# A change to a kernel

A Trainium2 kernel in Tile. Each change is traced through the code before it is run; then its result is given, and at the end why.

## The inputs

From the reference program:

~~~python
kernel_name = 'mk_conv_preact_d2_conv_nchw128_261b6a'
~~~

The reference program's inputs, by name, type and shape:

~~~text
x: float32 [8, 128, 128, 128]
L0_conv_temp_f: float32 [8, 1, 1]
L0_conv_w1: float32 [8, 128, 1, 1]
L0_conv_b1: float32 [8]
L0_conv_bn_gamma: float32 [8]
L0_conv_bn_beta: float32 [8]
L0_conv_bn_mean: float32 [8]
L0_conv_bn_var: float32 [8]
L0_conv_w2: float32 [128, 8, 1, 1]
L0_conv_b2: float32 [128]
L0_conv_projf_w: float32 [128, 256, 1, 1]
L0_conv_temp_s: float32 [8, 1, 1]
L0_conv_q1_w: float32 [128, 128, 1, 1]
L0_conv_q1_b: float32 [128]
L0_conv_k1_w: float32 [128, 128, 1, 1]
L0_conv_k1_b: float32 [128]
L0_conv_v1_w: float32 [128, 128, 1, 1]
L0_conv_v1_b: float32 [128]
L0_conv_q3_w: float32 [64, 2, 3, 3]
L0_conv_q5_w: float32 [64, 2, 5, 5]
L0_conv_k3_w: float32 [64, 2, 3, 3]
L0_conv_k5_w: float32 [64, 2, 5, 5]
L0_conv_v3_w: float32 [64, 2, 3, 3]
L0_conv_v5_w: float32 [64, 2, 5, 5]
L0_conv_c3_w: float32 [64, 2, 3, 3]
L0_conv_c5_w: float32 [64, 2, 5, 5]
L0_conv_projs_w: float32 [128, 256, 1, 1]
L1_conv_W_in: float32 [128, 512]
L1_conv_conv_w: float32 [256, 4]
L1_conv_conv_b: float32 [256]
L1_conv_W_xproj: float32 [256, 40]
L1_conv_W_dt: float32 [8, 256]
L1_conv_b_dt: float32 [256]
L1_conv_A_log: float32 [256, 16]
L1_conv_D_param: float32 [256]
L1_conv_W_out: float32 [256, 128]
~~~

## The kernel

This version passes the check below. Parts that the changes do not touch are left out, as marked.

~~~python
from contextlib import ExitStack
import numpy as np
import concourse.bass as bass
import concourse.tile as tile
from concourse import mybir
from concourse._compat import with_exitstack
F32 = mybir.dt.float32
AF = mybir.ActivationFunctionType
ALU = mybir.AluOpType
AX = mybir.AxisListType
PSUM = bass.MemoryType.PSUM
DRAM = bass.MemoryType.DRAM
B, C, H, W = 8, 128, 128, 128
HW = H * W
NH, HD = 8, 16
NG = C // 2
NK = C // 16
NU = 65
DI, DS, DR = 256, 16, 8
NORM_EPS = 1e-5
L2_EPS = 1e-12
GR = 33
PL = GR * GR
T = 512
_CONSTS = [
# ... lines 26 to 57 left out
    sel = np.zeros((128, 2, 4, 128))
# ... lines 59 to 69 left out
_WPACK = ["q", "k", "v", "pf1", "pf2", "ps1", "ps2"]
def _layout(a):
# ... lines 72 to 99 left out
    wx = np.zeros((128, 2, 128), np.float32)
# ... lines 101 to 104 left out
    o["gath"] = np.tile(np.eye(32, dtype=np.float32), (4, 1))
# ... lines 106 to 110 left out
class InOrder:
    def __init__(self, tc, engine):
        self.tc, self.engine, self.last = tc, engine, None
    def __getattr__(self, name):
        method = getattr(self.engine, name)
        def call(*args, **kwargs):
            made = method(*args, **kwargs)
            if self.last is not None:
                after = mybir.DependencyInfo(mybir.DependencyClass.NoSync, mybir.DependencyReason.DATA)
                self.tc.add_manual_dep(made.ins, self.last, after, reason="in order")
            self.last = made.ins.name
            return made
        return call
@with_exitstack
def tile_kernel(ctx: ExitStack, tc: tile.TileContext, I: dict, out: bass.AP):
    nc = tc.nc
    dram = ctx.enter_context(tc.tile_pool(name="dram", bufs=1, space=DRAM))
    last = ctx.enter_context(tc.tile_pool(name="last", bufs=1))
    layer0 = ctx.enter_context(ExitStack())
    keep = layer0.enter_context(tc.tile_pool(name="keep", bufs=1))
    def scratch(name, shape):
        return dram.tile(shape, F32, name=name)
    XN = scratch("XN", [B, C, HW])
    XR = scratch("XR", [B, C, HW])
    PQKVX = [scratch(f"P{n}", [B, C, 16, PL]) for n in "qkvx"]
    R1 = scratch("R1", [B, NK, HW])
    OFL = scratch("OFL", [B, C, HW])
    VS = scratch("VS", [B, NG, 128, 256])
    LS = scratch("LS", [B, NG, 128, 256])
    X1 = scratch("X1", [B, C, HW])
    cst = keep.tile([128, len(_CONSTS) * 128], F32, name="cst")
    nc.sync.dma_start(cst, I["consts"])
    def const(name, n=1):
        i = _CONSTS.index(name)
        return cst[:, i * 128 : (i + n) * 128]
    eye = const("ident")
    wp = keep.tile([128, len(_WPACK) * 128 + NK], F32, name="wp")
    nc.scalar.dma_start(wp, I["wpack"])
    def weight(name):
        i = _WPACK.index(name)
        return wp[:, i * 128 : (i + 1) * 128]
    w1T = wp[:, len(_WPACK) * 128 :]
    cvec = keep.tile([128, 5], F32, name="cvec")
    nc.scalar.dma_start(cvec, I["cvec"])
    eps = keep.tile([128, 1], F32, name="eps")
    nc.vector.memset(eps, NORM_EPS)
    rF = keep.tile([128, B], F32, name="rF")
    aS = keep.tile([128, B, HD], F32, name="aS")
    aF = keep.tile([128, B, 256], F32, name="aF")
    gn1 = last.tile([128, B, 2], F32, name="gn1")
    def group_norm(pool, psum, stats, scale, shift):
        mv = pool.tile([128, 2], F32, name="gn_mv")
        nc.vector.bn_aggr(mv, stats)
        gm = psum.tile([128, 512], F32, name="gn_gm", tag="ps")
        nc.tensor.matmul(gm[:, 0:1], lhsT=const("group4"), rhs=mv[:, 0:1], start=True, stop=True)
        d = pool.tile([128, 2], F32, name="gn_d")
        nc.vector.tensor_copy(d[:, 0:1], gm[:, 0:1])
        v = pool.tile([128, 1], F32, name="gn_v")
        nc.vector.tensor_tensor(d[:, 1:2], mv[:, 0:1], d[:, 0:1], ALU.subtract)
        nc.vector.scalar_tensor_tensor(v, d[:, 1:2], d[:, 1:2], mv[:, 1:2], ALU.mult, ALU.add)
        gv = psum.tile([128, 512], F32, name="gn_gv", tag="ps")
        nc.tensor.matmul(gv[:, 0:1], lhsT=const("group4"), rhs=v, start=True, stop=True)
        sd = pool.tile([128, 1], F32, name="gn_sd")
# ... lines 174 to 177 left out
    def attention(pool, psum, gram, r_row, r_col, temp):
        s = pool.tile([128, 128], F32, name="at_s")
        nc.vector.tensor_scalar(s, gram, r_row, None, ALU.mult)
        tp = psum.tile([128, 512], F32, name="at_t", tag="ps")
        nc.tensor.transpose(tp[:, :128], s, eye)
        a = pool.tile([128, 128], F32, name="at_a")
# ... lines 184 to 186 left out
        mx = pool.tile([128, 1], F32, name="at_m")
        nc.vector.tensor_reduce(mx, a, AX.X, ALU.max, negate=True)
        sm = pool.tile([128, 1], F32, name="at_sum")
        e = pool.tile([128, 128], F32, name="at_e")
        nc.scalar.activation(e, a, AF.Exp, bias=mx, accum_out=sm)
# ... lines 192 to 194 left out
    with tc.tile_pool(name="a_x", bufs=4) as xp_, tc.tile_pool(name="a_p", bufs=5) as pp_, tc.tile_pool(
        name="a_t", bufs=2
    ) as tp_, tc.tile_pool(name="a_s", bufs=2) as sp_, tc.tile_pool(name="a_ps", bufs=8, space=PSUM) as psum:
        XQ = HW // 4
        planes = {}
        for b in range(B):
            xts = [xp_.tile([128, XQ], F32, name="xt") for _ in range(4)]
            st = sp_.tile([128, 32, 6], F32, name="st")
# ... lines 203 to 206 left out
            ss = sp_.tile([128, 2], F32, name="ss")
            mv = group_norm(sp_, psum, st.rearrange("p a b -> p (a b)"), ss[:, 0:1], ss[:, 1:2])
            m = sp_.tile([128, 2], F32, name="m")
# ... lines 210 to 217 left out
            def group(R):
                q = min(R, 31) // 8
                if R == 8 * q:
                    nr = 9 if q == 3 else 8
                    for n in "qkvx":
                        t = planes[n] = pp_.tile([128, 4, 4, 9, GR], F32, name=f"p{n}", tag="planes")
# ... lines 224 to 238 left out
                for n in range(3):
                    ps = psum.tile([128, 4, W], F32, name="a_mm", tag="ps")
# ... lines 241 to 263 left out
            for i in range(HW // px):
# ... lines 265 to 277 left out
                r1 = tp_.tile([NK, px], F32, name="r1")
                for j in range(px // 512):
                    ps = psum.tile([128, 512], F32, name="a_mr", tag="ps")
# ... lines 281 to 286 left out
    with tc.tile_pool(name="b_x", bufs=1) as xp_, tc.tile_pool(name="b_g", bufs=1) as gp_, tc.tile_pool(
        name="b_w", bufs=3
    ) as wk, tc.tile_pool(name="b_s", bufs=2) as sp_, tc.tile_pool(name="b_ps", bufs=8, space=PSUM) as psum:
        xh = xp_.tile([128, C, W], F32, name="xh")
        w2 = gp_.tile([13 * (NK + 1), 13 * C], F32, name="w2")
        nc.sync.dma_start(w2, I["w2blk"])
        bn = gp_.tile([128, 5, NK], F32, name="bn")
        nc.sync.dma_start(bn.rearrange("p a k -> p (a k)"), I["bn"].partition_broadcast(128))
        bs = gp_.tile([128, 2, NK], F32, name="bs")
# ... lines 296 to 301 left out
        R = gp_.tile([128, NU, NK + 1], F32, name="R")
        nc.vector.memset(R, 1.0)
        tcm, cm, sm, sneg = const("tc"), const("cm"), const("sm"), const("sneg")
        for b in range(B):
# ... lines 306 to 308 left out
            r1h = sp_.tile([128, NK, W], F32, name="r1h")
            nc.scalar.dma_start(r1h, R1[b].rearrange("k (h w) -> h k w", w=W))
            for q in range(2):
                yp = psum.tile([128, 4, 128], F32, name="r_y", tag="ps")
                for k in range(4):
                    nc.tensor.matmul(yp[:, k, :], lhsT=r1h[:, 4 * q + k, :], rhs=tcm, start=True, stop=True)
                ys = wk.tile([128, 4, 128], F32, name="ys")
                nc.scalar.copy(ys, yp)
                rp = psum.tile([128, 512], F32, name="r_x", tag="ps")
# ... lines 318 to 326 left out
            G = gp_.tile([128, NU, C], F32, name="G")
            Gf = G.rearrange("p s c -> p (s c)")
            n13 = 13 * (NK + 1)
            for u in range(5):
                tp = psum.tile([128, 512], F32, name="r_t", tag="ps")
                nc.tensor.transpose(tp[:n13, :128], R[:, u * 13 : (u + 1) * 13, :].rearrange("p s k -> p (s k)"), eye)
                rt = wk.tile([n13, 128], F32, name="rt")
                nc.vector.tensor_copy(rt, tp[:n13, :128])
                for c0 in range(0, 13 * C, 512):
                    n = min(512, 13 * C - c0)
                    gp = psum.tile([128, 512], F32, name="r_g", tag="ps")
                    nc.tensor.matmul(gp[:, :n], lhsT=rt, rhs=w2[:, c0 : c0 + n], start=True, stop=True)
                    nc.scalar.activation(Gf[:, u * 13 * C + c0 : u * 13 * C + c0 + n], gp[:, :n], AF.Sigmoid)
            gram = psum.tile([128, 512], F32, name="f_gram", tag="ps")
            for d in (1, 0):
                xr = xp_.tile([128, C, 64], F32, name="xr")
# ... lines 343 to 351 left out
            fp = psum.tile([128, 512], F32, name="f_t", tag="ps")
# ... lines 353 to 356 left out
            def fft_y(g):
                yp = psum.tile([128, 4, 128], F32, name="x_y", tag="ps")
                for c in range(4):
                    nc.tensor.matmul(yp[:, c, :], lhsT=xh[:, 4 * g + c, :], rhs=tcm, start=True, stop=True)
                ys = wk.tile([128, 4, 128], F32, name="ys")
                nc.scalar.copy(ys, yp)
                live["y", g] = ys
            def fft_x(g):
                ys = live.pop(("y", g))
                xs = psum.tile([128, 4, 128], F32, name="x_x", tag="ps")
# ... lines 367 to 371 left out
                pr = wk.tile([128, 4, 128], F32, name="pr")
# ... lines 373 to 378 left out
            def fft_q(g):
                pr = live.pop(("p", g))
                qs = wk.tile([128, 2, 4, 128], F32, name="qs")
                for i in range(2):
                    qp = psum.tile([128, 2, 2, 128], F32, name="x_q", tag="ps")
# ... lines 384 to 394 left out
            def fft_o(g):
                qs = live.pop(("q", g))
                op = psum.tile([128, 4, 128], F32, name="x_o", tag="ps")
                nc.tensor.matmul(op, lhsT=const("a1"), rhs=qs[:, 0], start=True, stop=False)
                nc.tensor.matmul(op, lhsT=const("a2"), rhs=qs[:, 1], start=False, stop=True)
                if g % 2 == 0:
                    live["o"] = wk.tile([128, 8, 128], F32, name="ya")
                ya = live["o"]
                nc.scalar.activation(ya[:, 4 * (g % 2) : 4 * (g % 2) + 4, :], op, AF.Abs)
                if g % 2:
                    c0 = 4 * (g - 1)
                    nc.gpsimd.dma_start(OFL[b, c0 : c0 + 8].rearrange("c (h w) -> h c w", w=W), ya)
# ... lines 407 to 410 left out
    with tc.tile_pool(name="c_w", bufs=1) as cw_, tc.tile_pool(name="c_qk", bufs=1) as qkp, tc.tile_pool(
        name="c_x", bufs=3
    ) as srcp, tc.tile_pool(name="c_v", bufs=6) as vp_, tc.tile_pool(name="c_s", bufs=2) as sp_, tc.tile_pool(
        name="c_ps", bufs=6, space=PSUM
    ) as psum, tc.tile_pool(name="c_gr", bufs=1, space=PSUM) as gps_:
        taps = cw_.tile([128, NG // 4, 4, 4, 32], F32, name="taps")
# ... lines 417 to 422 left out
        def conv(b, cv, gq, use):
            src = srcp.tile([128, 2, PL], F32, name="src")
            for f in range(2):
                nc.sync.dma_start(src[:, f, :], PQKVX[cv][b + f, 8 * gq : 8 * gq + 8].rearrange("c n s -> (c n) s"))
            grid = src.rearrange("p f (i j) -> p f i j", j=GR)
            banks = [psum.tile([128, 2, 256], F32, name="c_mm", tag="ps") for _ in range(4)]
            for o in range(4):
                for r in range(4):
                    rs = slice(32 * r, 32 * r + 32)
                    for s in range(4):
                        y0, x0 = 8 * s + o // 2, o % 2
                        nc.tensor.matmul(
                            banks[r][32 * s : 32 * s + 32].rearrange("p f (i j) -> p f i j", j=32),
                            lhsT=taps[rs, gq, cv, o, :], rhs=grid[rs, :, y0 : y0 + 8, x0 : x0 + 32],
                            start=(o == 0), stop=(o == 3),
                        )
            for r in range(4):
                use(cv, 4 * gq + r, banks[r])
        def squares(cv, g, ps):
            for f in range(2):
                junk = sp_.tile([128, 256], F32, name="junk")
                nc.scalar.activation(junk, ps[:, f], AF.Square, accum_out=sq[:, f, cv, g : g + 1])
        def use_q(cv, g, ps):
            squares(cv, g, ps)
            nc.vector.tensor_scalar(qm[:, 0, g % HD], ps, ofkind[:, 0:1], None, ALU.mult)
            nc.vector.tensor_scalar(qm[:, 1, g % HD], ps, ofkind[:, 1:2], None, ALU.mult)
        def use_k(cv, g, ps):
            squares(cv, g, ps)
            nc.vector.tensor_copy(kk[:, g % HD], ps)
        def use_v(cv, g, ps):
            o = vp_.tile([128, 2, 256], F32, name="vst")
            if g % 2:
                nc.scalar.copy(o, ps)
            else:
                nc.vector.tensor_copy(o, ps)
            nc.scalar.dma_start((VS if cv == 2 else LS)[b : b + 2, g].rearrange("f p n -> p f n"), o)
        for b in range(0, B, 2):
            sq = sp_.tile([128, 2, 2, NG], F32, name="sq")
            at = gps_.tile([128, 2, 3, HD], F32, name="c_at")
            for blk in range(4):
                qm = qkp.tile([128, 2, HD, 2, 256], F32, name="qm")
                kk = qkp.tile([128, HD, 2, 256], F32, name="kk")
                for gq in range(4 * blk, 4 * blk + 4):
                    for cv, use in ((0, use_q), (2, use_v), (1, use_k)):
                        conv(b, cv, gq, use)
                for f in range(2):
                    gram = gps_.tile([128, HD], F32, name="c_gram")
                    for n in range(256):
                        j = n % 4
                        nc.tensor.matmul(
                            gram[32 * j : 32 * j + 32, :], lhsT=qm[:, :, :, f, n].rearrange("p a g -> p (a g)"),
                            rhs=kk[:, :, f, n], start=(n < 4), stop=(n >= 252),
                        )
                    gs = sp_.tile([128, HD], F32, name="gs")
                    nc.vector.tensor_copy(gs, gram)
                    js, gb = slice(32 * blk, 32 * blk + 32), slice(HD * blk, HD * blk + HD)
                    nc.tensor.matmul(at[js, f, 0], lhsT=sums4, rhs=gs, start=True, stop=True)
                    for n in range(2):
                        nc.tensor.matmul(at[js, f, 1 + n], lhsT=kinds, rhs=sq[:, f, n, gb], start=True, stop=True)
                for gq in range(4 * blk, 4 * blk + 4):
                    conv(b, 3, gq, use_v)
            for f in range(2):
                rn = sp_.tile([128, 2, HD], F32, name="rn")
                nc.scalar.activation(rn, at[:, f, 1:3], AF.Sqrt)
                nc.vector.tensor_scalar(rn, rn, L2_EPS, None, ALU.max)
                nc.vector.reciprocal(rn, rn)
                rq = sp_.tile([128, 1], F32, name="rq")
                nc.vector.tensor_tensor(rn[:, 0], rn[:, 0], same16, ALU.mult)
                nc.vector.tensor_reduce(rq, rn[:, 0], AX.X, ALU.add)
                a = sp_.tile([128, HD], F32, name="at_a")
                nc.vector.tensor_tensor(a, at[:, f, 0], rn[:, 1], ALU.mult)
                nc.vector.tensor_scalar(a, a, rq, cvec[:, 4:5], ALU.mult, ALU.mult)
                mx = sp_.tile([128, 1], F32, name="at_m")
                nc.vector.tensor_reduce(mx, a, AX.X, ALU.max, negate=True)
                sm = sp_.tile([128, 1], F32, name="at_sum")
                nc.scalar.activation(a, a, AF.Exp, bias=mx, accum_out=sm)
                nc.vector.reciprocal(sm, sm)
                nc.vector.tensor_scalar(aS[:, b + f, :], a, sm, None, ALU.mult)
    with tc.tile_pool(name="d_o", bufs=1) as op_, tc.tile_pool(name="d_v", bufs=2) as vp_, tc.tile_pool(
        name="d_k", bufs=3
    ) as kp, tc.tile_pool(
        name="d_w", bufs=3
    ) as wk, tc.tile_pool(name="d_s", bufs=2) as sp_, tc.tile_pool(name="d_ps", bufs=8, space=PSUM) as psum:
        RB = 4
        of = op_.tile([128, W, RB, H // RB], F32, name="of")
        for b in range(B):
            ab = sp_.tile([128, 128], F32, name="ab")
            nc.vector.tensor_tensor(
                ab.rearrange("p (a g) -> p a g", g=HD), const("blocks").rearrange("p (a g) -> p a g", g=HD),
                aS[:, b, :].unsqueeze(1).to_broadcast([128, NH, HD]), ALU.mult,
            )
            mp = psum.tile([128, 512], F32, name="d_m", tag="ps")
            nc.tensor.matmul(mp[:, :128], lhsT=ab, rhs=weight("ps1"), start=True, stop=True)
            mT = sp_.tile([128, 128], F32, name="mT")
            nc.vector.tensor_copy(mT, mp[:, :128])
            st = sp_.tile([128, 32, 6], F32, name="st")
            live = {}
            def mix(i):
                xn = kp.tile([128, RB, W], F32, name="d_xn")
                nc.sync.dma_start(xn.rearrange("p h w -> p (h w)"), XN[b, :, i * RB * W : (i + 1) * RB * W])
                ker = kp.tile([128, RB, 3, 128], F32, name="ker")
                nc.sync.dma_start(ker, I["ker"][:, i * RB : (i + 1) * RB])
                pq = wk.tile([128, RB, 256], F32, name="pq")
                for j in range(0, RB, 2):
                    ps = psum.tile([128, 2, 256], F32, name="d_a", tag="ps")
                    for r in range(2):
                        nc.tensor.matmul(ps[:, r, :], lhsT=xn[:, j + r, :], rhs=aF[:, b, :], start=True, stop=True)
                    nc.vector.tensor_copy(pq[:, j : j + 2, :], ps)
                live[i] = (pq, ker)
            def back(i):
                pq, ker = live.pop(i)
                sq = wk.tile([128, RB, 2, 128], F32, name="sq")
                for j in range(0, RB, 2):
                    ps = psum.tile([128, 2, 256], F32, name="d_b", tag="ps")
                    for r in range(2):
                        kr = ker[:, j + r].rearrange("p t m -> p (t m)")
                        nc.tensor.matmul(ps[:, r, :], lhsT=pq[:, j + r, 0:128], rhs=kr[:, 128:384], start=True, stop=False)
                        nc.tensor.matmul(ps[:, r, :], lhsT=pq[:, j + r, 128:256], rhs=kr[:, 0:256], start=False, stop=True)
                    nc.scalar.activation(sq[:, j : j + 2], ps.rearrange("p r (t m) -> p r t m", t=2), AF.Square)
                nc.gpsimd.tensor_tensor(sq[:, :, 0, :], sq[:, :, 0, :], sq[:, :, 1, :], ALU.add)
                nc.scalar.activation(
                    of[:, :, :, i].rearrange("p m e -> p e m"), sq[:, :, 0, :], AF.Sqrt
# ... lines 545 to 553 left out
            for i in range(HW // 512):
                px = slice(i * 512, (i + 1) * 512)
                ld = {}
                for name, frm in (("of", OFL), ("x", I["x"])):
                    ld[name] = wk.tile([128, 512], F32, name=f"d_{name}")
                    nc.sync.dma_start(ld[name], frm[b, :, px])
                if i % 4 == 0:
                    for name, frm in (("vs", VS), ("ls", LS)):
                        band[name] = vp_.tile([128, 16, 4, 32], F32, name=f"d_{name}")
# ... lines 563 to 570 left out
                ps = psum.tile([128, 512], F32, name="d_p", tag="ps")
                by4 = ps.rearrange("p (n j) -> p n j", j=32)
                nc.tensor.matmul(ps, lhsT=weight("pf2"), rhs=ld["of"], start=True, stop=False)
                nc.tensor.matmul(by4, lhsT=mT, rhs=ld["vs"], start=False, stop=False)
                nc.tensor.matmul(by4, lhsT=weight("ps2"), rhs=ld["ls"], start=False, stop=False)
                nc.tensor.matmul(ps, lhsT=weight("pf1"), rhs=off[:, px], start=False, stop=True)
                x1 = wk.tile([128, 512], F32, name="x1")
                nat = [t.rearrange("p (y j e) -> p y e j", y=4, e=4) for t in (x1, ld["x"])]
                nc.vector.tensor_tensor(nat[0], ps.rearrange("p (y e j) -> p y e j", y=4, e=4), nat[1], ALU.add)
                nc.vector.bn_stats(st[:, i, :], x1)
                nc.gpsimd.dma_start(X1[b, :, px], x1)
            group_norm(sp_, psum, st.rearrange("p a b -> p (a b)"), gn1[:, b, 0:1], gn1[:, b, 1:2])
    layer0.close()
    NCH = HW // T
    NQ, NM, NR, NBK = 4, 4, 32, DI // 32
    QR = 32
    with tc.tile_pool(name="e_c", bufs=1) as cp, tc.tile_pool(name="e_w", bufs=2) as wk, tc.tile_pool(
        name="e_h", bufs=3
    ) as hp, tc.tile_pool(name="e_d", bufs=3, space=DRAM) as dp, tc.tile_pool(
        name="e_y", bufs=1, space=PSUM
    ) as yps, tc.tile_pool(name="e_b", bufs=2, space=PSUM) as bps, tc.tile_pool(
        name="e_a", bufs=1, space=PSUM
    ) as hbp, tc.tile_pool(name="e_g", bufs=2, space=PSUM) as psum:
        sel = cp.tile([128, 2, NM, 128], F32, name="sel")
        nc.sync.dma_start(sel.rearrange("p a n d -> p (a n d)"), I["sel"])
        gath = cp.tile([128, NR], F32, name="gath")
        nc.sync.dma_start(gath, I["gath"])
        win = cp.tile([128, 2 * DI], F32, name="win")
        nc.sync.dma_start(win, I["win"])
        wx = cp.tile([128, 2, 128], F32, name="wx")
        nc.sync.dma_start(wx.rearrange("p a n -> p (a n)"), I["wx"])
        wdt = cp.tile([128, DI], F32, name="wdt")
        nc.sync.dma_start(wdt, I["wdt"])
        wout = cp.tile([128, 2, C], F32, name="wout")
        nc.sync.dma_start(wout.rearrange("p a c -> p (a c)"), I["wout"])
        dv = cp.tile([128, 6], F32, name="dv")
        nc.sync.dma_start(dv, I["dvec"])
        conv_b, b_dt, d_par = dv[:, 0:2], dv[:, 2:4], dv[:, 4:6]
        dg = cp.tile([128, 2, 128], F32, name="dg")
        nc.sync.dma_start(dg[:, 0, :], I["consts"][:, 0:128])
        nc.vector.tensor_scalar(dg[:, 1, :], dg[:, 0, :], d_par[:, 1:2], None, ALU.mult)
        nc.vector.tensor_scalar(dg[:, 0, :], dg[:, 0, :], d_par[:, 0:1], None, ALU.mult)
        A = cp.tile([128, NM, NBK], F32, name="A")
        nc.sync.dma_start(A.rearrange("p m k -> p (m k)"), I["alog"])
        nc.scalar.activation(A, A, AF.Exp)
        nc.vector.tensor_scalar(A, A, -1.0, None, ALU.mult)
        wf = cp.tile([128, 4, DI], F32, name="wf")
        nc.sync.dma_start(wf.rearrange("p a d -> p (a d)"), I["cw"].partition_broadcast(128))
        for k in range(4):
            nc.vector.tensor_tensor(wf[:, k, :], wf[:, k, :], win[:, 0:DI], ALU.mult)
        state = cp.tile([128, NM, NBK], F32, name="state")
        ch = {}
        total = B * NCH
        RT = T // W
        image = {}
        def load(i):
            b, k = divmod(i, NCH)
            xin = wk.tile([128, T], F32, name="xin", bufs=3)
            nc.sync.dma_start(xin, X1[b, :, k * T : (k + 1) * T])
            ch[i] = {"xin": xin}
        def rows_of(b, r0):
            t = wk.tile([128, W, QR], F32, name="acc")
            nc.sync.dma_start(t, X1[b].rearrange("c (w h) -> c w h", h=H)[:, :, r0 : r0 + QR])
            image[b, r0] = t
        pe, dve, act, gps = (InOrder(tc, e) for e in (nc.tensor, nc.vector, nc.scalar, nc.gpsimd))
        def spread(i, j, m):
            ps = (psum if j else bps).tile([128, T], F32, name="e_bc", tag="ps" if j else "bp")
            pe.matmul(ps, lhsT=sel[:, j, m, :], rhs=ch[i]["dbl"], start=True, stop=True)
            ch[i]["bc"[j], m] = ps
        def spread_c(i, m):
            t = wk.tile([128, T], F32, name="crep", bufs=4)
            act.copy(t, ch[i]["c", m])
            ch[i]["c", m] = t
        def repeat(i, what, h):
            t = wk.tile([128, 4, T], F32, name=f"{what}rep", bufs=4)
            d = ch[i][what + "d"][h]
            for q in range(NQ):
                nc.sync.dma_start(t[q * NR : (q + 1) * NR], d.rearrange("(k r) t -> r k t", r=NR))
            ch[i][what, h] = t
        def norm(i):
            b, k = divmod(i, NCH)
            c = ch[i]
            u = c["u"] = wk.tile([128, 3 + T], F32, name="u")
            act.activation(u[:, 3:], c["xin"], AF.Identity, bias=gn1[:, b, 1:2], scale=gn1[:, b, 0:1])
            if k:
                act.copy(u[:, 0:3], ch[i - 1]["u"][:, T : T + 3])
            else:
                gps.memset(u[:, 0:3], 0.0)
            c["xc"] = wk.tile([128, 2, T], F32, name="xc")
            c["sz"] = wk.tile([128, 2, T], F32, name="sz")
            c["dl"] = wk.tile([128, 2, T], F32, name="dl", bufs=1)
            c["du"] = wk.tile([128, 2, T], F32, name="du", bufs=1)
            c["dld"] = dp.tile([2, 128, T], F32, name="dld")
            c["dud"] = dp.tile([2, 128, T], F32, name="dud")
        def conv(i, h):
            c = ch[i]
            ps = c["xcp", h] = psum.tile([128, T], F32, name="e_xc", tag="ps")
            for t in range(4):
                pe.matmul(
                    ps, lhsT=wf[:, t, h * 128 : (h + 1) * 128], rhs=c["u"][:, t : t + T], start=(t == 0), stop=(t == 3)
                )
        def conv_act(i, h):
            c = ch[i]
            act.activation(c["xc"][:, h, :], c.pop(("xcp", h)), AF.Silu, bias=conv_b[:, h : h + 1])
        def gate(i, h):
            c = ch[i]
            ps = psum.tile([128, T], F32, name="e_z", tag="ps")
            pe.matmul(ps, lhsT=win[:, DI + h * 128 : DI + (h + 1) * 128], rhs=c["u"][:, 3:], start=True, stop=True)
            act.activation(c["sz"][:, h, :], ps, AF.Silu)
        def xproj(i):
            c = ch[i]
            ps = c["xp"] = psum.tile([128, T], F32, name="e_x", tag="ps")
            for h in range(2):
                pe.matmul(ps, lhsT=wx[:, h, :], rhs=c["xc"][:, h, :], start=(h == 0), stop=(h == 1))
        def xproj_act(i):
            c = ch[i]
            c["dbl"] = wk.tile([128, T], F32, name="dbl")
            act.copy(c["dbl"], c.pop("xp"))
        def step_size(i, h):
            c = ch[i]
            ps = c["dp", h] = psum.tile([128, T], F32, name="e_dt", tag="ps")
            pe.matmul(ps, lhsT=wdt[:, h * 128 : (h + 1) * 128], rhs=c["dbl"], start=True, stop=True)
        def step_size_act(i, h):
            c = ch[i]
            act.activation(c["dl"][:, h, :], c.pop(("dp", h)), AF.Softplus, bias=b_dt[:, h : h + 1])
        def drive(i):
            c = ch[i]
            gps.tensor_tensor(c["du"], c["dl"], c["xc"], ALU.mult)
            for what in ("dl", "du"):
                nc.sync.dma_start(c[what + "d"].rearrange("h p t -> p h t"), c[what])
                for h in range(2):
                    repeat(i, what, h)
        def gated(i):
            c = ch[i]
            c["yt"] = wk.tile([128, 2, T], F32, name="yt", bufs=1)
            dve.tensor_tensor(c["yt"], c.pop("y"), c["sz"], ALU.mult)
        def project(i):
            c = ch[i]
            ps = c["o"] = psum.tile([128, T], F32, name="e_o", tag="ps")
            for h in range(2):
                pe.matmul(ps, lhsT=wout[:, h, :], rhs=c["yt"][:, h, :], start=(h == 0), stop=(h == 1))
        def residual(i):
            b, k = divmod(i, NCH)
            r = k * RT % QR
            acc = image[b, k * RT - r]
            o = acc[:, :, r : r + RT].rearrange("p w h -> p h w")
            dve.tensor_tensor(o, ch[i].pop("o").rearrange("p (h w) -> p h w", w=W), o, ALU.add)
            if r + RT == QR:
                to = out[b].rearrange("c (w h) -> c w h", h=H)[:, :, k * RT - r : k * RT - r + QR]
                nc.scalar.dma_start(to, image.pop((b, k * RT - r)))
        def skip(i):
            c = ch[i]
            c["y"] = yps.tile([128, 2, T], F32, name="y")
            for h in range(2):
                for j in range(4):
                    js = slice(j * NR, (j + 1) * NR)
                    pe.matmul(
                        c["y"][js, h, :], lhsT=dg[:, h, js], rhs=c["xc"][:, h, :],
                        start=True, stop=False, skip_group_check=True,
                    )
        ST = 16
        def where(n):
            i, s = divmod(n, ST)
            return i, s // 4, s % 4
        dAs, hss, hcs = {}, {}, {}
        def decay(n):
            i, m, g = where(n)
            for j in range(2):
                kk = 2 * g + j
                dA = hp.tile([128, T], F32, name="dA", bufs=6)
                act.activation(dA, ch[i]["dl", g // 2][:, kk % 4, :], AF.Exp, scale=A[:, m, kk : kk + 1])
                dAs[n, j] = dA
        def scan(n):
            i, m, g = where(n)
            hb = hbp.tile([128, 2, T], F32, name="hb")
            du = ch[i]["du", g // 2][:, 2 * (g % 2) : 2 * (g % 2) + 2, :]
            dve.tensor_tensor(hb, ch[i]["b", m].unsqueeze(1).to_broadcast([128, 2, T]), du, ALU.mult)
            hs = hss[n] = hp.tile([128, 2, T], F32, name="hs")
            for j in range(2):
                h0 = state[:, m, 2 * g + j : 2 * g + j + 1] if i % NCH else 0.0
                dve.tensor_tensor_scan(hs[:, j, :], dAs.pop((n, j)), hb[:, j, :], h0, ALU.mult, ALU.add)
            hc = hcs[n] = hp.tile([128, 2, T], F32, name="hc", bufs=5)
            gps.tensor_tensor(hc, hs, ch[i]["c", m].unsqueeze(1).to_broadcast([128, 2, T]), ALU.mult)
        def keep_state(n):
            i, m, g = where(n)
            act.copy(state[:, m, 2 * g : 2 * g + 2], hss.pop(n)[:, :, T - 1])
        def add(n):
            i, m, g = where(n)
            for j in range(4):
                pe.matmul(
                    ch[i]["y"][j * NR : (j + 1) * NR, g // 2, :], lhsT=gath, rhs=hcs[n - 1 + j // 2][:, j % 2, :],
                    start=False, stop=(m == NM - 1), skip_group_check=True,
                )
            del hcs[n - 1], hcs[n]
        def prepare(i):
            return {
                0: [lambda: norm(i)],
                2: [lambda: conv(i, 0)],
                4: [lambda: conv(i, 1)],
                5: [lambda: conv_act(i, 0), lambda: conv_act(i, 1), lambda: gate(i, 0), lambda: gate(i, 1)],
                6: [lambda: xproj(i)],
                7: [lambda: xproj_act(i), lambda: step_size(i, 0), lambda: step_size(i, 1)],
                8: [lambda: step_size_act(i, 0), lambda: step_size_act(i, 1), lambda: drive(i)],
                12: [lambda: spread(i, 0, 0)],
                14: [lambda: spread(i, 1, 0), lambda: spread_c(i, 0)],
            }
        load(0)
        load(1)
        for fs in prepare(0).values():
            for f in fs:
                f()
        decay(0)
        decay(1)
        for n in range(total * ST):
            i, s = divmod(n, ST)
            b, k = divmod(i, NCH)
            if s == 0:
                if i + 2 < total:
                    load(i + 2)
                if k * RT % QR == 0:
                    rows_of(b, k * RT)
                ahead = prepare(i + 1) if i + 1 < total else {}
            if n:
                keep_state(n - 1)
            if n + 2 < total * ST:
                decay(n + 2)
            scan(n)
            if s % 4 == 0 and s < 12:
                spread(i, 0, s // 4 + 1)
            if s % 4 == 2 and s < 12:
                spread(i, 1, s // 4 + 1)
                spread_c(i, s // 4 + 1)
            if n and s % 2 == 0:
                add(n - 1)
            if s == 1:
                if i:
                    gated(i - 1)
                    project(i - 1)
                skip(i)
            if s == 3 and i:
                residual(i - 1)
            for f in ahead.get(s, ()):
                f()
        add(total * ST - 1)
        gated(total - 1)
        project(total - 1)
        residual(total - 1)
def kernel(**inputs):
    import concourse.bacc as bacc
    from concourse.bass_utils import run_bass_kernel_spmd
    nc = bacc.Bacc("TRN2", target_bir_lowering=False, num_devices=1)
    arrays, ins = {}, {}
    for name, a in _layout(inputs).items():
        arrays[f"in_{name}"] = a
        ins[name] = nc.dram_tensor(f"in_{name}", a.shape, mybir.dt.from_np(a.dtype), kind="ExternalInput").ap()
    out = nc.dram_tensor("out_0", (B, C, HW), F32, kind="ExternalOutput").ap()
    with tile.TileContext(nc) as tc:
        tile_kernel(tc, ins, out)
    r = run_bass_kernel_spmd(nc, [arrays], core_ids=[0])
    return r.results[0]["out_0"].reshape(B, C, H, W)
~~~

## The check

Each version is built for the chip and then run in the instruction-level simulator with its race detector on. The run must end, and the outputs must be finite and agree with the reference within bounds. A version can fail by a data race, a semaphore race, a deadlock, NaN or inf, wrong values, a read of memory that it has not written, or a refusal by the build. The simulator fills memory that was never written with NaN and refuses most reads of bytes that still belong to an earlier tile. Tile gives a tile its slot at its first write; tiles of one tag take their slots in the order in which the code first writes them, while other ready work may be reordered; a deadlock over slots is found when the kernel is built.

## Change 1, to the kernel above

~~~diff
--- before.py
+++ after.py
@@ -589,8 +589,8 @@
     ) as hp, tc.tile_pool(name="e_d", bufs=3, space=DRAM) as dp, tc.tile_pool(
         name="e_y", bufs=1, space=PSUM
     ) as yps, tc.tile_pool(name="e_b", bufs=2, space=PSUM) as bps, tc.tile_pool(
-        name="e_a", bufs=1, space=PSUM
-    ) as hbp, tc.tile_pool(name="e_g", bufs=2, space=PSUM) as psum:
+        name="e_a", bufs=2, space=PSUM
+    ) as hbp, tc.tile_pool(name="e_g", bufs=1, space=PSUM) as psum:
         sel = cp.tile([128, 2, NM, 128], F32, name="sel")
         nc.sync.dma_start(sel.rearrange("p a n d -> p (a n d)"), I["sel"])
         gath = cp.tile([128, NR], F32, name="gath")
@@ -625,7 +625,7 @@
         image = {}
         def load(i):
             b, k = divmod(i, NCH)
-            xin = wk.tile([128, T], F32, name="xin", bufs=3)
+            xin = wk.tile([128, T], F32, name="xin", bufs=2)
             nc.sync.dma_start(xin, X1[b, :, k * T : (k + 1) * T])
             ch[i] = {"xin": xin}
         def rows_of(b, r0):
@@ -633,20 +633,14 @@
             nc.sync.dma_start(t, X1[b].rearrange("c (w h) -> c w h", h=H)[:, :, r0 : r0 + QR])
             image[b, r0] = t
         pe, dve, act, gps = (InOrder(tc, e) for e in (nc.tensor, nc.vector, nc.scalar, nc.gpsimd))
-        def spread(i, j, m):
-            ps = (psum if j else bps).tile([128, T], F32, name="e_bc", tag="ps" if j else "bp")
-            pe.matmul(ps, lhsT=sel[:, j, m, :], rhs=ch[i]["dbl"], start=True, stop=True)
-            ch[i]["bc"[j], m] = ps
-        def spread_c(i, m):
-            t = wk.tile([128, T], F32, name="crep", bufs=4)
-            act.copy(t, ch[i]["c", m])
-            ch[i]["c", m] = t
-        def repeat(i, what, h):
-            t = wk.tile([128, 4, T], F32, name=f"{what}rep", bufs=4)
-            d = ch[i][what + "d"][h]
-            for q in range(NQ):
-                nc.sync.dma_start(t[q * NR : (q + 1) * NR], d.rearrange("(k r) t -> r k t", r=NR))
-            ch[i][what, h] = t
+        ST = 16
+        SHARED = (0, 2)
+        def where(n):
+            i, s = divmod(n, ST)
+            h, m, g = s // 8, s // 2 % 4, s % 2
+            return i, h, m, g, g == 1 and m in SHARED
+        def there(i):
+            return 0 <= i < total
         def norm(i):
             b, k = divmod(i, NCH)
             c = ch[i]
@@ -656,165 +650,205 @@
                 act.copy(u[:, 0:3], ch[i - 1]["u"][:, T : T + 3])
             else:
                 gps.memset(u[:, 0:3], 0.0)
-            c["xc"] = wk.tile([128, 2, T], F32, name="xc")
-            c["sz"] = wk.tile([128, 2, T], F32, name="sz")
-            c["dl"] = wk.tile([128, 2, T], F32, name="dl", bufs=1)
-            c["du"] = wk.tile([128, 2, T], F32, name="du", bufs=1)
-            c["dld"] = dp.tile([2, 128, T], F32, name="dld")
-            c["dud"] = dp.tile([2, 128, T], F32, name="dud")
+            c["xz"] = wk.tile([128, 4, T], F32, name="xz")
         def conv(i, h):
             c = ch[i]
-            ps = c["xcp", h] = psum.tile([128, T], F32, name="e_xc", tag="ps")
+            ps = psum.tile([128, T], F32, name="e_xc", tag="ps")
             for t in range(4):
                 pe.matmul(
                     ps, lhsT=wf[:, t, h * 128 : (h + 1) * 128], rhs=c["u"][:, t : t + T], start=(t == 0), stop=(t == 3)
                 )
-        def conv_act(i, h):
-            c = ch[i]
-            act.activation(c["xc"][:, h, :], c.pop(("xcp", h)), AF.Silu, bias=conv_b[:, h : h + 1])
+            act.activation(c["xz"][:, h, :], ps, AF.Identity, bias=conv_b[:, h : h + 1])
         def gate(i, h):
             c = ch[i]
             ps = psum.tile([128, T], F32, name="e_z", tag="ps")
             pe.matmul(ps, lhsT=win[:, DI + h * 128 : DI + (h + 1) * 128], rhs=c["u"][:, 3:], start=True, stop=True)
-            act.activation(c["sz"][:, h, :], ps, AF.Silu)
+            act.copy(c["xz"][:, 2 + h, :], ps)
+        def silu(i):
+            act.activation(ch[i]["xz"], ch[i]["xz"], AF.Silu)
         def xproj(i):
             c = ch[i]
-            ps = c["xp"] = psum.tile([128, T], F32, name="e_x", tag="ps")
+            ps = psum.tile([128, T], F32, name="e_x", tag="ps")
             for h in range(2):
-                pe.matmul(ps, lhsT=wx[:, h, :], rhs=c["xc"][:, h, :], start=(h == 0), stop=(h == 1))
-        def xproj_act(i):
-            c = ch[i]
+                pe.matmul(ps, lhsT=wx[:, h, :], rhs=c["xz"][:, h, :], start=(h == 0), stop=(h == 1))
             c["dbl"] = wk.tile([128, T], F32, name="dbl")
-            act.copy(c["dbl"], c.pop("xp"))
-        def step_size(i, h):
-            c = ch[i]
-            ps = c["dp", h] = psum.tile([128, T], F32, name="e_dt", tag="ps")
-            pe.matmul(ps, lhsT=wdt[:, h * 128 : (h + 1) * 128], rhs=c["dbl"], start=True, stop=True)
-        def step_size_act(i, h):
-            c = ch[i]
-            act.activation(c["dl"][:, h, :], c.pop(("dp", h)), AF.Softplus, bias=b_dt[:, h : h + 1])
+            act.copy(c["dbl"], ps)
+        def step_sizes(i):
+            c = ch[i]
+            c["dl"] = wk.tile([128, 2, T], F32, name="dl", bufs=1)
+            for h in range(2):
+                ps = psum.tile([128, T], F32, name="e_dt", tag="ps")
+                pe.matmul(ps, lhsT=wdt[:, h * 128 : (h + 1) * 128], rhs=c["dbl"], start=True, stop=True)
+                act.activation(c["dl"][:, h, :], ps, AF.Softplus, bias=b_dt[:, h : h + 1])
         def drive(i):
             c = ch[i]
-            gps.tensor_tensor(c["du"], c["dl"], c["xc"], ALU.mult)
+            c["du"] = wk.tile([128, 2, T], F32, name="du", bufs=1)
+            gps.tensor_tensor(c["du"], c["dl"], c["xz"][:, 0:2, :], ALU.mult)
+            d = {}
             for what in ("dl", "du"):
-                nc.sync.dma_start(c[what + "d"].rearrange("h p t -> p h t"), c[what])
-                for h in range(2):
-                    repeat(i, what, h)
+                d[what] = dp.tile([2, 128, T], F32, name=what + "d")
+                nc.sync.dma_start(d[what].rearrange("h p t -> p h t"), c.pop(what))
+            for h in range(2):
+                for what in ("dl", "du"):
+                    t = wk.tile([128, 4, T], F32, name=f"{what}rep", bufs=3)
+                    for q in range(NQ):
+                        nc.sync.dma_start(t[q * NR : (q + 1) * NR], d[what][h].rearrange("(k r) t -> r k t", r=NR))
+                    c[what, h] = t
+        def spread_b(i, h, m):
+            ps = bps.tile([128, T], F32, name="e_b", tag="bp")
+            pe.matmul(ps, lhsT=sel[:, 0, m, :], rhs=ch[i]["dbl"], start=True, stop=True)
+            ch[i]["b", h, m] = ps
+        def share_b(i, m):
+            t = ch[i]["bs", m] = wk.tile([128, T], F32, name="brep")
+            act.copy(t, ch[i]["b", 0, m])
+        def spread_c(i, m):
+            ps = psum.tile([128, T], F32, name="e_cs", tag="ps")
+            pe.matmul(ps, lhsT=sel[:, 1, m, :], rhs=ch[i]["dbl"], start=True, stop=True)
+            t = ch[i]["c", m] = wk.tile([128, T], F32, name="crep", bufs=4)
+            act.copy(t, ps)
+        dAs, hbs, hss, hcs = {}, {}, {}, {}
+        def decay(n):
+            i, h, m, g, shared = where(n)
+            if shared:
+                both = hbp.tile([128, 2, T], F32, name="dAp", tag="hb")
+            for j in range(2):
+                kk = 4 * h + 2 * g + j
+                dA = both[:, j, :] if shared else hp.tile([128, T], F32, name="dA", bufs=6)
+                act.activation(dA, ch[i]["dl", h][:, kk % 4, :], AF.Exp, scale=A[:, m, kk : kk + 1])
+                dAs[n, j] = dA
+        def product(n):
+            i, h, m, g, shared = where(n)
+            du = ch[i]["du", h][:, 2 * g : 2 * g + 2, :]
+            if shared:
+                hb = hp.tile([128, 2, T], F32, name="hbs", bufs=2)
+                gps.tensor_tensor(hb, ch[i]["bs", m].unsqueeze(1).to_broadcast([128, 2, T]), du, ALU.mult)
+            else:
+                hb = hbp.tile([128, 2, T], F32, name="hb", tag="hb")
+                dve.tensor_tensor(hb, ch[i]["b", h, m].unsqueeze(1).to_broadcast([128, 2, T]), du, ALU.mult)
+            hbs[n] = hb
+        def scan(n):
+            i, h, m, g, _ = where(n)
+            hb = hbs.pop(n)
+            hs = hss[n] = hp.tile([128, 2, T], F32, name="hs")
+            for j in range(2):
+                kk = 4 * h + 2 * g + j
+                h0 = state[:, m, kk : kk + 1] if i % NCH else 0.0
+                dve.tensor_tensor_scan(hs[:, j, :], dAs.pop((n, j)), hb[:, j, :], h0, ALU.mult, ALU.add)
+        def keep_state(n):
+            i, h, m, g, _ = where(n)
+            act.copy(state[:, m, 4 * h + 2 * g : 4 * h + 2 * g + 2], hss.pop(n)[:, :, T - 1])
+        def weigh(n):
+            i, h, m, g, _ = where(n)
+            hc = hcs[n] = hp.tile([128, 2, T], F32, name="hc", bufs=5)
+            gps.tensor_tensor(hc, hss[n], ch[i]["c", m].unsqueeze(1).to_broadcast([128, 2, T]), ALU.mult)
+        def skip(i, h):
+            c = ch[i]
+            c["y", h] = yps.tile([128, T], F32, name="y")
+            for j in range(4):
+                js = slice(j * NR, (j + 1) * NR)
+                pe.matmul(
+                    c["y", h][js, :], lhsT=dg[:, h, js], rhs=c["xz"][:, h, :], start=True, stop=False, skip_group_check=True
+                )
+        def add(n):
+            i, h, m, g, _ = where(n)
+            for j in range(4):
+                pe.matmul(
+                    ch[i]["y", h][j * NR : (j + 1) * NR, :], lhsT=gath, rhs=hcs[n + j // 2][:, j % 2, :],
+                    start=False, stop=(m == NM - 1), skip_group_check=True,
+                )
+            del hcs[n], hcs[n + 1]
+        def leave(i, h):
+            c = ch[i]
+            if h == 0:
+                c["ys"] = wk.tile([128, 2, T], F32, name="ys", bufs=1)
+            act.copy(c["ys"][:, h, :], c.pop(("y", h)))
         def gated(i):
             c = ch[i]
-            c["yt"] = wk.tile([128, 2, T], F32, name="yt", bufs=1)
-            dve.tensor_tensor(c["yt"], c.pop("y"), c["sz"], ALU.mult)
+            gps.tensor_tensor(c["ys"], c["ys"], c["xz"][:, 2:4, :], ALU.mult)
         def project(i):
             c = ch[i]
-            ps = c["o"] = psum.tile([128, T], F32, name="e_o", tag="ps")
+            ps = psum.tile([128, T], F32, name="e_o", tag="ps")
             for h in range(2):
-                pe.matmul(ps, lhsT=wout[:, h, :], rhs=c["yt"][:, h, :], start=(h == 0), stop=(h == 1))
+                pe.matmul(ps, lhsT=wout[:, h, :], rhs=c["ys"][:, h, :], start=(h == 0), stop=(h == 1))
+            c["eo"] = wk.tile([128, T], F32, name="eo", bufs=1)
+            act.copy(c["eo"], ps)
         def residual(i):
             b, k = divmod(i, NCH)
             r = k * RT % QR
             acc = image[b, k * RT - r]
             o = acc[:, :, r : r + RT].rearrange("p w h -> p h w")
-            dve.tensor_tensor(o, ch[i].pop("o").rearrange("p (h w) -> p h w", w=W), o, ALU.add)
+            gps.tensor_tensor(o, ch[i].pop("eo").rearrange("p (h w) -> p h w", w=W), o, ALU.add)
             if r + RT == QR:
                 to = out[b].rearrange("c (w h) -> c w h", h=H)[:, :, k * RT - r : k * RT - r + QR]
                 nc.scalar.dma_start(to, image.pop((b, k * RT - r)))
-        def skip(i):
-            c = ch[i]
-            c["y"] = yps.tile([128, 2, T], F32, name="y")
-            for h in range(2):
-                for j in range(4):
-                    js = slice(j * NR, (j + 1) * NR)
-                    pe.matmul(
-                        c["y"][js, h, :], lhsT=dg[:, h, js], rhs=c["xc"][:, h, :],
-                        start=True, stop=False, skip_group_check=True,
-                    )
-        ST = 16
-        def where(n):
+        beside = [
+            (0, 0, lambda i: spread_c(i, 1)),
+            (0, 1, norm),
+            (1, 0, lambda i: spread_b(i, 0, 2)),
+            (1, -1, lambda i: add(ST * i + 14)),
+            (1, 1, lambda i: conv(i, 0)),
+            (2, 0, lambda i: share_b(i, 2)),
+            (2, 0, lambda i: spread_c(i, 2)),
+            (2, -1, lambda i: leave(i, 1)),
+            (2, 0, lambda i: skip(i, 0)),
+            (3, 0, lambda i: spread_b(i, 0, 3)),
+            (3, 0, lambda i: add(ST * i)),
+            (3, -1, gated),
+            (3, 1, lambda i: conv(i, 1)),
+            (4, 0, lambda i: spread_c(i, 3)),
+            (5, 0, lambda i: spread_b(i, 1, 0)),
+            (5, 0, lambda i: add(ST * i + 2)),
+            (5, 1, lambda i: gate(i, 0)),
+            (5, 1, lambda i: gate(i, 1)),
+            (5, 1, silu),
+            (6, 1, xproj),
+            (7, 0, lambda i: spread_b(i, 1, 1)),
+            (7, 0, lambda i: add(ST * i + 4)),
+            (7, 1, step_sizes),
+            (7, 1, drive),
+            (8, -1, project),
+            (9, 0, lambda i: spread_b(i, 1, 2)),
+            (9, 0, lambda i: add(ST * i + 6)),
+            (9, -1, residual),
+            (10, 0, lambda i: leave(i, 0)),
+            (10, 0, lambda i: skip(i, 1)),
+            (11, 0, lambda i: spread_b(i, 1, 3)),
+            (11, 0, lambda i: add(ST * i + 8)),
+            (13, 1, lambda i: spread_b(i, 0, 0)),
+            (13, 0, lambda i: add(ST * i + 10)),
+            (14, 1, lambda i: spread_c(i, 0)),
+            (14, 1, lambda i: share_b(i, 0)),
+            (15, 1, lambda i: spread_b(i, 0, 1)),
+            (15, 0, lambda i: add(ST * i + 12)),
+        ]
+        load(0)
+        for n in range(-ST, (total + 1) * ST):
             i, s = divmod(n, ST)
-            return i, s // 4, s % 4
-        dAs, hss, hcs = {}, {}, {}
-        def decay(n):
-            i, m, g = where(n)
-            for j in range(2):
-                kk = 2 * g + j
-                dA = hp.tile([128, T], F32, name="dA", bufs=6)
-                act.activation(dA, ch[i]["dl", g // 2][:, kk % 4, :], AF.Exp, scale=A[:, m, kk : kk + 1])
-                dAs[n, j] = dA
-        def scan(n):
-            i, m, g = where(n)
-            hb = hbp.tile([128, 2, T], F32, name="hb")
-            du = ch[i]["du", g // 2][:, 2 * (g % 2) : 2 * (g % 2) + 2, :]
-            dve.tensor_tensor(hb, ch[i]["b", m].unsqueeze(1).to_broadcast([128, 2, T]), du, ALU.mult)
-            hs = hss[n] = hp.tile([128, 2, T], F32, name="hs")
-            for j in range(2):
-                h0 = state[:, m, 2 * g + j : 2 * g + j + 1] if i % NCH else 0.0
-                dve.tensor_tensor_scan(hs[:, j, :], dAs.pop((n, j)), hb[:, j, :], h0, ALU.mult, ALU.add)
-            hc = hcs[n] = hp.tile([128, 2, T], F32, name="hc", bufs=5)
-            gps.tensor_tensor(hc, hs, ch[i]["c", m].unsqueeze(1).to_broadcast([128, 2, T]), ALU.mult)
-        def keep_state(n):
-            i, m, g = where(n)
-            act.copy(state[:, m, 2 * g : 2 * g + 2], hss.pop(n)[:, :, T - 1])
-        def add(n):
-            i, m, g = where(n)
-            for j in range(4):
-                pe.matmul(
-                    ch[i]["y"][j * NR : (j + 1) * NR, g // 2, :], lhsT=gath, rhs=hcs[n - 1 + j // 2][:, j % 2, :],
-                    start=False, stop=(m == NM - 1), skip_group_check=True,
-                )
-            del hcs[n - 1], hcs[n]
-        def prepare(i):
-            return {
-                0: [lambda: norm(i)],
-                2: [lambda: conv(i, 0)],
-                4: [lambda: conv(i, 1)],
-                5: [lambda: conv_act(i, 0), lambda: conv_act(i, 1), lambda: gate(i, 0), lambda: gate(i, 1)],
-                6: [lambda: xproj(i)],
-                7: [lambda: xproj_act(i), lambda: step_size(i, 0), lambda: step_size(i, 1)],
-                8: [lambda: step_size_act(i, 0), lambda: step_size_act(i, 1), lambda: drive(i)],
-                12: [lambda: spread(i, 0, 0)],
-                14: [lambda: spread(i, 1, 0), lambda: spread_c(i, 0)],
-            }
-        load(0)
-        load(1)
-        for fs in prepare(0).values():
-            for f in fs:
-                f()
-        decay(0)
-        decay(1)
-        for n in range(total * ST):
-            i, s = divmod(n, ST)
-            b, k = divmod(i, NCH)
             if s == 0:
-                if i + 2 < total:
+                if there(i + 2):
                     load(i + 2)
-                if k * RT % QR == 0:
-                    rows_of(b, k * RT)
-                ahead = prepare(i + 1) if i + 1 < total else {}
-            if n:
+                elif i == -1:
+                    load(1)
+                if there(i) and i % NCH * RT % QR == 0:
+                    rows_of(i // NCH, i % NCH * RT)
+            if there((n - 1) // ST):
                 keep_state(n - 1)
-            if n + 2 < total * ST:
-                decay(n + 2)
-            scan(n)
-            if s % 4 == 0 and s < 12:
-                spread(i, 0, s // 4 + 1)
-            if s % 4 == 2 and s < 12:
-                spread(i, 1, s // 4 + 1)
-                spread_c(i, s // 4 + 1)
-            if n and s % 2 == 0:
-                add(n - 1)
-            if s == 1:
-                if i:
-                    gated(i - 1)
-                    project(i - 1)
-                skip(i)
-            if s == 3 and i:
-                residual(i - 1)
-            for f in ahead.get(s, ()):
-                f()
-        add(total * ST - 1)
-        gated(total - 1)
-        project(total - 1)
-        residual(total - 1)
+            for ahead in (1, 2):
+                m = n + ahead
+                if there(m // ST) and where(m)[-1] == (ahead == 1):
+                    decay(m)
+            if there((n + 1) // ST) and not where(n + 1)[-1]:
+                product(n + 1)
+            if there((n + 2) // ST) and where(n + 2)[-1]:
+                product(n + 2)
+            if there(i):
+                scan(n)
+                weigh(n)
+            for step, rel, f in beside:
+                if step == s and there(i + rel):
+                    f(i + rel)
+            if s == ST - 1:
+                ch.pop(i - 1, None)
 def kernel(**inputs):
     import concourse.bacc as bacc
     from concourse.bass_utils import run_bass_kernel_spmd
~~~

### Trace

**Step 1. The diff in order.**
- Pools: `e_a` goes from `bufs=1` to 2, `e_g` from 2 to 1.
- `xin` goes from `bufs=3` to 2.
- `where` now maps s to h = s//8, m = s//2%4, g = s%2. Steps s = 1, 5, 9, 13 are `shared`.
- `xc` and `sz` become one tile `xz` [128,4,T] in `wk`, with no `bufs` of its own.
- `conv`, `gate`, `xproj` and `step_sizes` evacuate their bank at once. `silu` runs once over `xz`.
- `drive`: the `dlrep`/`durep` tags go from 4 slots to 3.
- `spread_b`, `share_b`, `spread_c`: tags `bp`, `brep`, `ps`, `crep`.
- `decay`/`product`: tag `hb` holds either `dAp` or `hb`; `hbs` is new in SBUF.
- `skip`/`add`/`leave`: `y` is one bank per half; `ys` is an SBUF copy.
- `gated` and `residual` move to GpSimd; `project` evacuates to `eo`.
- The `beside` table and the loop from -16 to 16(total+1)-1 replace `prepare`.

**Step 2. PSUM space.** `y` is 2 KiB, one bank. `bp` takes 2 banks, `hb` 2 × 2 = 4, `ps` 1. 1+2+4+1 = 8 banks, which is the number the Trainium skill's PSUM page gives. It fits.

**Step 3. SBUF space.**
- Constants: about 14,752 bytes.
- `wk`: xin 4096, acc 32768, crep 8192, two rep tags 49152, u about 4128, xz 16384, dbl 4096, dl+du 8192, brep 4096, ys 4096, eo 2048; that is 137,248.
- `hp`: dA 12288, hbs 8192, hs 12288, hc 20480; that is 53,248.
- The sum is 205,248, and `gn1` adds 64. About 212,992 is usable, so more than 7 KiB is left.

**Step 4. Operands.** Does GpSimd touch PSUM anywhere?
- The shared `product` reads `bs` and `du`, both SBUF, and writes `hbs`.
- `gated` reads `ys` and `xz`; `residual` reads `eo` and `acc`. All are SBUF.
- The scan has one PSUM input in either form: `dAp` with `hbs`, or `dA` with `hb`.

These operands are legal.

**Step 5. Tag `hb`, 2 slots.** In iteration n, `where(m)[-1] == (ahead == 1)` makes `decay(n+1)` write `dAp` when n+1 is shared. Otherwise `product(n+1)` writes `hb`. So each step has exactly one tile, in order. Tile n+1 takes the slot of n-1, whose last reader `scan(n-1)` stands one iteration earlier. This closes.

**Step 6. Tag `bp`, 2 slots.** The writes are at s = 13, 15, 1, 3, 5, 7, 9, 11.
- (0,2) at s=1 takes the slot of (0,0), last read by `product` at s=15.
- (0,3) at s=3 takes the slot of (0,1), last read at s=2.
- (1,0) at s=5 takes (0,2), read up to s=3.
- (1,1) at s=7 takes (0,3), read up to s=6.
- (0,0) of i+1 at s=13 takes (1,2), read at s=11.
- (0,1) of i+1 at s=15 takes (1,3), read at s=14.

Every release precedes the write in the code.

**Step 7. `brep` and `crep`.**
- `brep` for m=0 is written at s=14 over the one last read by `product(9)` in iteration 7. For m=2 it is written at s=2 over one last read in iteration 11.
- `crep` is written at s = 14, 0, 2, 4, over tiles last read at 9, 11, 13, 15.

Both hold.

**Step 8. `dlrep`/`durep`, 3 slots.** `drive(i+1)` runs at s=7 of i. Tile (i+1,0) takes the slot of (i-1,1), already finished. Tile (i+1,1) takes that of (i,0). Its last readers are `decay(7)` in iteration 5 and `product(7)` in iteration 6, before the `beside` calls of 7. Three slots are enough.

**Step 9. Tags `y`, `ps`, `ys`.**
- `y`: `leave(i,0)` precedes `skip(i,1)` at s=10, and `leave(i-1,1)` precedes `skip(i,0)` at s=2.
- `ps`: each function copies the bank out before the next request.
- `ys`: first written by `leave(i,0)` at s=10, after `project(i-1)` at s=8.

These are in order.

**Step 10. Tag `xz`, 2 slots from `name="e_w", bufs=2`.** Who holds a slot when a third tile is first written?
- `norm(i+1)` at s=0 only makes the object.
- The first write is at s=1 through `(1, 1, lambda i: conv(i, 0))`: `act.activation(c["xz"][:, h, :], ps, AF.Identity, ...)`.
- Tile i's `xz` is still needed by `skip(i, 0)` at s=2 and by later reads.
- Tile i-1's `xz` is read by `(3, -1, gated)`: `gps.tensor_tensor(c["ys"], c["ys"], c["xz"][:, 2:4, :], ALU.mult)`.

So three tiles are wanted in two slots.

**Step 11. By hand.**
- i = -1: `xz` 0 is written at s=1 and takes slot 0.
- i = 0: `xz` 1 is written at s=1 and takes slot 1.
- i = 1: at s=1 (n = 17), `conv(2, 0)` issues the ACT write of `xz` 2. It needs slot 0, held by `xz` 0 until its last accessor `gated(0)`, which the code places at s=3 (n = 19).

**Step 12. Could `gated(0)` run ahead of that write?** It reads `ys`, whose second half is written by `leave(0, 1)`: `act.copy(c["ys"][:, h, :], c.pop(("y", h)))`, from `(2, -1, lambda i: leave(i, 1))`. Both that copy and the activation go through `act`, an `InOrder`. Its `add_manual_dep(made.ins, self.last, after, ...)` chains each ACT instruction behind the previous one. The copy at n=18 therefore stands behind the activation at n=17.

The cycle is: activation of `conv(2,0)` → release of `xz` 0 → `gated(0)` → `leave(0,1)` → activation of `conv(2,0)`. Reordering other ready work cannot break it.

**Step 13. Did the earlier schedule have this shape?** There `gated(i-1)` ran at s=1, and `conv_act(i+1, ...)` and `gate(i+1, ...)` at s=5, so the `sz` slot was free before its write. The new table reverses that order.

**Step 14. Remaining places.**
- `u`: written at s=0 over u(i-1), whose last reader is `norm(i)`'s copy of its tail, an iteration block earlier.
- `dA`: at most three steps of two tiles, within 6 slots.
- `hc`: `add` two steps behind keeps at most 5 alive. At s=1, for example, 14, 15, 0 and 1 are alive.
- Python keys: `load(1)` comes at i=-1, and `ch.pop(i - 1)` comes only at s=15, after `residual(i-1)` at s=9. No missing key.
- The left-out `_constants`, `_layout` and earlier phases are unchanged by the diff.

**Step 15. Weighing.** The only fault found is the `xz` slot cycle. It is certain on every schedule and arises while slots are allotted, before any value is computed. The forecast is a deadlock over slots, found at build time.

Verdict before the run: it deadlocks (chance of passing: 3 in 100).

### Result

The version deadlocked.

~~~text
DeadlockException: Deadlock detected!
Tile acc_64744 (needed by I-64745, InstDMACopy from kernel.py::633) is waiting for a slot of tag 'acc' (without tag= or offset=, a tile's tag is its name) of pool 'e_w' (bufs=2); all of that tag's slots are held by acc_59328, acc_62029.
Tile e_cs_59715 (needed by I-59716, InstMatmult from kernel.py::117) is waiting for a slot of tag 'ps' of pool 'e_g' (bufs=1); all of that tag's slots are held by e_xc_59695.
Tile xz_59676 (needed by I-59700, InstActivation from kernel.py::117) is waiting for a slot of tag 'xz' (without tag= or offset=, a tile's tag is its name) of pool 'e_w' (bufs=2); all of that tag's slots are held by xz_59250, xz_59349.
Tile xin_60332 (needed by I-60333, InstDMACopy from kernel.py::629) is waiting for a slot of tag 'xin' (without tag= or offset=, a tile's tag is its name) of pool 'e_w' (bufs=2); all of that tag's slots are held by xin_59654, xin_59993.
If the tiles on a line above must be live at the same time, raise bufs= for their tag or give some of them another tag.
  line 861, in kernel: with tile.TileContext(nc) as tc:
~~~

## Trying a fix

Steps 10 to 12 found this fault. In the message, xz_59676, needed by I-59700, is the third tile; xz_59250 and xz_59349 hold both slots of `bufs=2`. The lines for acc, ps and xin name waiters too. With `xz` one tile in two slots, the first `conv` can be moved behind `gated`; a third `xz` would exceed step 3's usable space.

~~~diff
--- before.py
+++ after.py
@@ -787,5 +787,4 @@
             (1, 0, lambda i: spread_b(i, 0, 2)),
             (1, -1, lambda i: add(ST * i + 14)),
-            (1, 1, lambda i: conv(i, 0)),
             (2, 0, lambda i: share_b(i, 2)),
             (2, 0, lambda i: spread_c(i, 2)),
@@ -795,4 +794,5 @@
             (3, 0, lambda i: add(ST * i)),
             (3, -1, gated),
+            (3, 1, lambda i: conv(i, 0)),
             (3, 1, lambda i: conv(i, 1)),
             (4, 0, lambda i: spread_c(i, 3)),
~~~

Both `conv` calls now follow `gated(i - 1)`, the last reader of the old `xz`, and still precede `silu` at step 5. The two share the single `ps` bank, but each copies it out before the next request. No space is added. Recounting the other tags finds every release before its reuse in code order. What remains is a synchronization or value fault that the deadlock hid. Chance of passing: 85 in 100.

The patched version passed the check.

The run confirms that with both `conv` calls behind `gated(i - 1)` the build ends and the outputs are right; the patched version was not run on a chip. The patch cures the fault for the check and keeps `xz` at its size. It gives up the place of the next chunk's first convolution at step 1, ahead of `leave`, `skip` and `gated` of steps 2 and 3. The moved line was tested alone.

## Why change 1 failed

A tile that must wait for a slot cannot be written by an instruction on which the slot's own last reader depends. The check states that a slot is given at first write; `InOrder` supplies the forced order on `act`. Before the change, `conv_act` and `gate` at s = 5 made the first writes of `xc` and `sz`, after `gated` and `skip` at s = 1.

On a chip. The build stops while the instructions are being ordered, so no program exists and nothing reaches a chip.

The trace in hindsight. The forecast was right, and steps 10 to 12 decided it. Step 3's sum recounts to 205,248 bytes, and steps 5 to 9 give release points that stand before the next writes in the code. The patched version leaves those tags, the PSUM layout and the tile sizes as the change made them, so its pass supports them in the simulator. Step 14 set left-out parts aside as unchanged, and nothing in the verdict rested on them.

To carry over. When values with different lifetimes are merged into one tile in a software pipeline, or a tile's first write is moved earlier, compare the first write of any part with the last read of every part, bufs tiles back. Follow any forced in-order engine chain between the two.
